# A change to a kernel

A Trainium2 kernel in raw Bass. Each change is traced through the code before it is run; then its result is given, and at the end why.

## The inputs

From the reference program:

~~~python
kernel_name = 'mk_gps_d2_gnn_r32_b6d010'
~~~

The reference program's inputs, by name, type and shape:

~~~text
x: float32 [625, 256]
src: int32 [20000]
dst: int32 [20000]
L0_gnn_W0: float32 [256, 256]
L0_gnn_a_src0: float32 [256]
L0_gnn_a_dst0: float32 [256]
L0_gnn_b0: float32 [256]
L0_gnn_W1: float32 [256, 256]
L0_gnn_a_src1: float32 [256]
L0_gnn_a_dst1: float32 [256]
L0_gnn_b1: float32 [256]
L0_gnn_W2: float32 [256, 256]
L0_gnn_a_src2: float32 [256]
L0_gnn_a_dst2: float32 [256]
L0_gnn_b2: float32 [256]
L0_gnn_gamma0: float32 [256]
L0_gnn_beta0: float32 [256]
L0_gnn_gamma1: float32 [256]
L0_gnn_beta1: float32 [256]
L0_mix_Wq: float32 [4, 256, 256]
L0_mix_Wk: float32 [4, 256, 256]
L0_mix_Wv: float32 [4, 256, 256]
L0_mix_Wo: float32 [4, 256, 256]
L0_mix_bo: float32 [4, 256]
L0_mix_ln1_g: float32 [4, 256]
L0_mix_ln1_b: float32 [4, 256]
L0_mix_W1: float32 [4, 256, 1024]
L0_mix_b1: float32 [4, 1024]
L0_mix_W2: float32 [4, 1024, 256]
L0_mix_b2: float32 [4, 256]
L0_mix_ln2_g: float32 [4, 256]
L0_mix_ln2_b: float32 [4, 256]
L0_ffn_Wg: float32 [8, 256]
L0_ffn_bg: float32 [8]
L0_ffn_W1: float32 [8, 1024, 256]
L0_ffn_b1: float32 [8, 1024]
L0_ffn_W2: float32 [8, 256, 1024]
L0_ffn_b2: float32 [8, 256]
L1_gnn_W_u: float32 [8, 256]
L1_gnn_b_u: float32 [8]
L1_gnn_W_v: float32 [8, 256]
L1_mix_Wq: float32 [256, 256]
L1_mix_Wk: float32 [256, 256]
L1_mix_Wv: float32 [256, 256]
L1_mix_Wm: float32 [256, 256]
L1_mix_W1: float32 [512, 512]
L1_mix_W2: float32 [512, 256]
L1_mix_g1: float32 [256]
L1_mix_b1: float32 [256]
L1_mix_g2: float32 [256]
L1_mix_b2: float32 [256]
L1_ffn_gate_w: float32 [256, 16]
L1_ffn_gate_b: float32 [16]
L1_ffn_w1: float32 [16, 256, 512]
L1_ffn_b1: float32 [16, 512]
L1_ffn_w2: float32 [16, 512, 256]
L1_ffn_b2: float32 [16, 256]
L1_ffn_gamma: float32 [256]
L1_ffn_beta: float32 [256]
~~~

## The kernel

This version passes the check below. Parts that the changes do not touch are left out, as marked.

~~~python
from contextlib import ExitStack
import concourse.bass as bass
from concourse import mybir
F32 = mybir.dt.float32
BF16 = mybir.dt.bfloat16
F16 = mybir.dt.float16
I32 = mybir.dt.int32
U32 = mybir.dt.uint32
ALU = mybir.AluOpType
ACT = mybir.ActivationFunctionType
AX = mybir.AxisListType
P = 128
N = 625
NT = 5
NP = NT * P
LAST = N - (NT - 1) * P
D = 256
KD = D // P
EDGES = 20000
EP = 125
ET = EDGES // EP
EG = 4
EGN = ET // EG
GAT = 3
# ... lines 25 to 27 left out
FF = 1024
# ... lines 29 to 62 left out
def build(nc, t):
    ctx = ExitStack()
    with ctx:
        def sb(name, shape, dt=F32):
            return ctx.enter_context(nc.sbuf_tensor(name, shape, dt))
        def sem(name):
            return ctx.enter_context(nc.semaphore(name))
# ... lines 70 to 78 left out
        x_mix = sb("x_mix", [P, NT, D])
        x_bias = sb("x_bias", [P, NT, D])
        normed = sb("normed", [P, NT, D])
# ... lines 82 to 88 left out
        present = sb("present", [1, NT * EGN])
        span_f = sb("span_f", [1, 2, NT])
        span_g = sb("span_g", [1, 1, NT])
        marked = sb("marked", [1, NT * EGN])
        group_f = sb("group_f", [1, EGN])
        group_r = sb("group_r", [1, EGN])
        zero_b = sb("zero_b", [EP, 512], BF16)
        span_i = sb("span_i", [1, 2, NT], I32)
# ... lines 97 to 144 left out
        both = sb("both", [P, NT, E1])
        before = sb("before", [P, NT + 1, E1])
# ... lines 147 to 173 left out
        xn_tok = gat_out[:, :, 0:D]
# ... lines 175 to 181 left out
        hid_chunk = flat(att_T[:])[:, 0:FF].rearrange("p (j n) -> p j n", n=P)
# ... lines 183 to 191 left out
        mps = ctx.enter_context(nc.psum_tensor("mps", [P, 6 * 512], F32))
        gps = ctx.enter_context(nc.psum_tensor("gps", [P, 2 * 512], F32))
        def bank(b, n=NP):
# ... lines 195 to 232 left out
        S = {n: sem("s_" + n) for n in names}
        block = ctx.enter_context(nc.Block())
        @block.sync
        def _(sp):
# ... lines 237 to 239 left out
            sp.dma_start(edge_i[:, 0, :], t["src"]).then_inc(S["edges_loaded"], 16)
# ... lines 241 to 252 left out
            sp.dma_start(rows[:], t["rows"].broadcast_to([P, NROW])).then_inc(S["rows_loaded"], 16)
            sp.dma_start(gat_w[:, :, :, 0:D], t["gat_w"]).then_inc(S["gatw_loaded"], 16)
            load_ff(0, t["ff_w1"][0], t["ff_w2"][0])
            sp.dma_start(a_rows, t["a_rows"].broadcast_to([P, GAT * 2 * D])).then_inc(S["arows_loaded"], 16)
            sp.dma_start(xs.rearrange("(c p) d -> p c d", p=P), zero_x[:, None, :].broadcast_to([P, CHUNKS, D]))\
              .then_inc(S["slots_written"], 16)
            sp.dma_start(ys.rearrange("(c p) d -> p c d", p=P), zero_x[:, None, :].broadcast_to([P, CHUNKS, D]))\
# ... lines 260 to 280 left out
            def moe(m, experts):
                sp.wait_ge(S["scattered"], 16 * 2 * NT * (m + 1))
# ... lines 283 to 288 left out
                for e in range(experts):
                    n = sp.value_load(chunk_i[0:1, e:e + 1], min_val=1, max_val=NT)
                    with sp.Fori(0, n):
                        sp.reg_add(no, no, 1)
                        sp.reg_add(written, written, 16)
                        sp.wait_ge(S["y_kept"], sp.snap(no))
                        here = sp.snap(at, min_val=0, max_val=(CHUNKS - 1) * P)
# ... lines 296 to 299 left out
                    elif m == 0 and e + 2 == E0:
                        load_ff(DEPTH + E0, t["mix1_w1"], t["mix1_w2"])
                    elif m == 1 and e + 4 < E1:
                        load_expert(e + 4)
# ... lines 304 to 309 stand in the diff
            load_expert(0)
            load_expert(2)
            moe(1, E1)
            sp.wait_ge(S["out_ready"], NT - 1)
            sp.dma_start(t["out"][0:(NT - 1) * P].rearrange("(t p) d -> p t d", p=P), normed[:, 0:NT - 1, :]).then_inc(S["stored"], 16)
            sp.wait_ge(S["out_ready"], NT)
            sp.dma_start(t["out"][(NT - 1) * P:N], normed[0:LAST, NT - 1, :]).then_inc(S["stored"], 16)
            sp.wait_ge(S["stored"], 32)
        @block.gpsimd
        def _(pool):
            steps = [0]
            def link(ins):
                steps[0] += 1
                ins.then_inc(S["pool_step"], 1)
                pool.wait_ge(S["pool_step"], steps[0])
# ... lines 325 to 332 left out
            pool.sem_inc(S["xpad_zero"], 1)
# ... lines 334 to 340 left out
            pool.iota(group_f[0:1, :], pattern=[[1, EGN]], base=1, channel_multiplier=0, allow_small_or_imprecise_dtypes=True)
            link(pool.memset(below[:], 1.0))
            pool.affine_select(out=below[:], in_=below[:], compare_op=ALU.is_gt, fill=0.0, base=0,
# ... lines 344 to 352 left out
            pool.memset(zero_b[:], 0.0)
# ... lines 354 to 359 left out
            for i in range(DEPTH):
# ... lines 361 to 366 left out
                pool.tensor_tensor(x_bias[:], x_mix[:], row("bo", i)[:, None, :].broadcast_to([P, NT, D]),
                                   ALU.add).then_inc(S["xbias_ready"], 1)
                if 1 <= i < GAT:
# ... lines 370 to 373 left out
                ins = pool.tensor_tensor(x_bias[:], x_mix[:], row("ff_b2", i)[:, None, :].broadcast_to([P, NT, D]), ALU.add)
                if i == DEPTH - 1:
                    link(ins)
                    pool.wait_ge(S["agg_kept"], GAT)
# ... lines 378 to 381 left out
            def exchange(m):
                pool.wait_ge(S["slots_written"], 32)
                pool.wait_ge(S["slots_ready"], m + 1)
                for s in range(2):
                    for i in range(NT):
                        n = P if i < NT - 1 else LAST
                        pool.indirect_dma_start(xs, bass.IndirectOffsetOnAxis(ap=slot_i[0:n, s, i:i + 1], axis=0), normed[0:n, i, :],
                                                None).then_inc(S["scattered"], 16)
# ... lines 390 to 393 left out
                for i in range(NT):
                    for s in range(2):
                        n = P if i < NT - 1 else LAST
                        pool.indirect_dma_start(picked[m][0:n, s, i, :], None, ys,
                                                bass.IndirectOffsetOnAxis(ap=slot_i[0:n, s, i:i + 1], axis=0)).then_inc(S["gathered%d" % i], 16)
# ... lines 399 to 403 left out
            pool.wait_ge(S["norm_ready"], LAYER2_NORM)
            pool.memset(xh[:, :, :, DH:DH + 1], 1.0)
            pool.tensor_copy(xh[:, :, :, 0:DH], xn_tok[:].rearrange("p t (c h) -> p t h c", h=HEADS)).then_inc(S["xh_ready"], 1)
# ... lines 407 to 413 left out
            pool.tensor_tensor(normed[:], normed[:], x_mix[:], ALU.add).then_inc(S["mix1_added"], 1)
# ... lines 415 to 420 left out
        def _(act):
            steps = [0]
            def link(ins):
                steps[0] += 1
                ins.then_inc(S["act_step"], 1)
                act.wait_ge(S["act_step"], steps[0])
# ... lines 427 to 451 left out
            def gat_sums(l):
                for i in range(NT):
                    act.wait_ge(S["agg_filled"], NT * l + i + 1)
                    act.activation(gat_out[:, i, :], gps[:, (i % 2) * 512:(i % 2) * 512 + D + 1], ACT.Copy).then_inc(S["agg_copied"], 1)
# ... lines 456 to 466 left out
            def gat_turn(l):
                for k in range(KD):
                    act.wait_ge(S["gatT_filled"], KD * l + k + 1)
                    act.activation(gat_pre[:, k, :], gps[:, 0:NP], ACT.Identity, bias=col("gat_b", l, k)).then_inc(S["gatT_kept"], 1)
# ... lines 471 to 509 left out
            def moe(m, experts, width):
# ... lines 511 to 519 left out
                Q = width // P // 4
# ... lines 521 to 530 left out
                for e in range(experts):
                    n = act.value_load(chunk_i[0:1, e:e + 1], min_val=1, max_val=NT)
                    with act.Fori(0, n):
                        act.wait_ge(S["x_turned"], act.snap(turned_no))
                        act.reg_add(turned_no, turned_no, 1)
                        copy_chunk()
                        for h in range(2):
                            act.reg_add(halves_no, halves_no, 1)
                            act.wait_ge(S["half_filled"], act.snap(halves_no))
# ... lines 540 to 543 left out
                            ins.then_inc(S["half_act"], 1)
# ... lines 545 to 561 left out
            def first_exponentials(h):
# ... lines 563 to 567 left out
                for i in range(NT):
                    ins = act.activation(head_prob[h % 2][:, i, :], gps[:, 0:NP], ACT.Exp, bias=su[:, i, h:h + 1])
                ins.then_inc(S["hr1_used"], 1)
            def second_exponentials(h):
                act.wait_ge(S["hr2_filled"], h + 1)
                for i in range(NT):
                    if h:
                        act.wait_ge(S["prob2_taken"], NT * (GAT + h - 1) + i + 1)
# ... lines 576 to 581 left out
            for h in range(1, HEADS + 1):
# ... lines 583 to 588 left out
                act.activation(head_T[:], mps[0:DH + 1, 0:NP], ACT.Copy).then_inc(S["hagg_kept"], 1)
            moe(1, E1, H1)
        @block.vector
        def _(dve):
            steps = [0]
            def link(ins):
                steps[0] += 1
                ins.then_inc(S["dve_step"], 1)
                dve.wait_ge(S["dve_step"], steps[0])
            norms, turns = [0], [0]
            def normalise(src, dst, stats_taken=False):
                norms[0] += 1
                if not stats_taken:
                    for i in range(NT):
                        ins = dve.bn_stats(stats[:, i, :], src[:, i, :])
# ... lines 604 to 608 left out
                for i in range(NT):
                    ins = dve.tensor_scalar(dst[:, i, :], src[:, i, :], mv[:, i, 0:1], rstd[:, i:i + 1],
                                            ALU.subtract, ALU.mult)
                return ins
            def normT_half(dst, g=None, b=None):
# ... lines 614 to 617 left out
                else:
                    ins = dve.tensor_scalar(dst, bank(4), g, b, ALU.mult, ALU.add)
# ... lines 620 to 622 left out
            link(dve.tensor_copy(edge_f[:], edge_i[:]))
            for b in range(NT):
                link(dve.tensor_scalar(in_block[:, b, :], edge_f[:, 1, :], float(P * b), None, ALU.is_ge))
                ins = dve.scalar_tensor_tensor(out=in_block[:, b, :], in0=edge_f[:, 1, :], scalar=float(P * (b + 1)),
# ... lines 627 to 653 stand in the diff
                first = dve.value_load(span_i[0:1, 0, b:b + 1], min_val=0, max_val=EGN - 1)
                last = dve.value_load(span_i[0:1, 1, b:b + 1], min_val=1, max_val=EGN)
                with dve.Fori(first, last) as g:
                    for u in range(2):
                        dve.reg_add(turn_no, turn_no, 1)
                        dve.wait_ge(S["hot_free"], dve.snap(turn_no))
                        for s in range(EG // 2):
                            c = bass.ds(g * EG + u * (EG // 2) + s, 1)
# ... lines 662 to 666 left out
                dve.tensor_copy(count_dst[:, b, :], gps[:, 0:NP])
                dve.tensor_scalar(no_edge[:, b, :], gps[:, 0:NP], 0.0, NOEDGE, ALU.is_equal, ALU.mult).then_inc(S["count_kept"], 1)
            dve.wait_ge(S["x_loaded"], 32)
            link(normalise(x_res, x_mix))
            dve.sem_inc(S["norm_ready"], 1)
            normT_half(gat_in[:, 0, :])
            def score_weights():
# ... lines 674 to 676 left out
                for l in range(GAT):
                    for n in range(2):
                        for k in range(KD):
                            s0 = ((l * 2 + n) * KD + k) * D
                            ins = dve.tensor_tensor_reduce(flat(hidden[:, 0:NT, :])[:, s0:s0 + D], gat_w[:, l, k, 0:D], a_rows[:, (2 * l + n) * D:(2 * l + n + 1) * D], 1.0, 0.0, ALU.mult,
                                                           ALU.add, gat_w[:, l, k, D + n:D + n + 1])
                ins.then_inc(S["gatw_ready"], 1)
            def gat_shift(l):
                dve.wait_ge(S["srow_filled"], l + 1)
                for i in range(NT):
                    ins = dve.tensor_tensor_reduce(unused[i], gps[:, 0:N], no_edge[:, i, 0:N], 1.0, NOEDGE * 2, ALU.add,
# ... lines 688 to 690 left out
                link(dve.scalar_tensor_tensor(out=score_max[:], in0=score_max[:], scalar=NOEDGE / 2, in1=score_max[:],
                                              op0=ALU.is_gt, op1=ALU.mult))
                link(dve.tensor_tensor(tiny[:, 0:NT], score_max[:], score[:, :, 1], ALU.add))
                link(dve.scalar_tensor_tensor(out=tiny2[:, 0:NT], in0=tiny[:, 0:NT], scalar=0.2, in1=tiny[:, 0:NT],
                                              op0=ALU.mult, op1=ALU.max))
                dve.tensor_tensor(shift[:, 0, :], score[:, :, 1], tiny2[:, 0:NT], ALU.subtract)
                dve.tensor_scalar(score2[:], score[:, :, 0], 0.2, None, ALU.mult)
                dve.scalar_tensor_tensor(out=shift[:, 1, :], in0=score[:, :, 1], scalar=0.2, in1=tiny2[:, 0:NT],
                                         op0=ALU.mult, op1=ALU.subtract).then_inc(S["shift_ready"], 1)
            def probabilities(n, p1, p2):
# ... lines 701 to 703 left out
                def counted(i):
                    dve.wait_ge(S["prob2_taken"], n + i + 1)
                    dve.scalar_tensor_tensor(out=p1[:, i, :], in0=p1[:, i, :], scalar=1.0, in1=count_src[:, i, :],
                                             op0=ALU.min, op1=ALU.mult).then_inc(S["prob_ready"], 1)
# ... lines 708 to 712 left out
            def gat_normalise(l):
# ... lines 714 to 716 left out
                dve.tensor_tensor(gat_out[:, :, 0:D], gat_out[:, :, 0:D], tiny2[:, 0:NT, None].broadcast_to([P, NT, D]),
                                  ALU.mult).then_inc(S["agg_kept"], 1)
            def gat_batchnorm(l):
# ... lines 720 to 729 left out
                link(dve.tensor_tensor(bn_scale[:], bn_rstd[:], cols[:, c:c + KD], ALU.mult))
                link(dve.tensor_tensor(bn_shift[:], bn_mv[:, :, 0], bn_scale[:], ALU.mult))
# ... lines 732 to 741 left out
            def residual(n, name, layer, out):
                dve.wait_ge(S["xbias_ready"], n)
                def add(i0, i1):
                    link(dve.tensor_tensor(out[:, i0:i1, :], tiles(mps[:, 0:NT * D])[:, i0:i1, :], x_bias[:, i0:i1, :], ALU.add))
                    return out
                stats_by_bank(name, layer, add)
                dve.sem_inc(S["x_updated"], 1)
            for i in range(DEPTH):
                link(normalise(x_mix, normed, stats_taken=i > 0))
# ... lines 751 to 756 stand in the diff
                    gat_normalise(i - 1)
                dve.wait_ge(S["qv_filled"], 2 * i + 1)
                heads = mps[:, 0:NT * D].rearrange("p (g c) -> p g c", c=DH)
                link(dve.tensor_reduce(q_max[:], heads, AX.X, ALU.max))
                qh = q_tok[:].rearrange("p t (g c) -> p (t g) c", c=DH)
                dve.tensor_tensor(qh, heads, q_max[:, :, None].broadcast_to([P, NT * HEADS, DH]),
                                  ALU.subtract).then_inc(S["q_shifted"], 1)
                dve.wait_ge(S["q_exped"], i + 1)
                link(dve.tensor_reduce(q_max[:], qh, AX.X, ALU.add))
                link(dve.reciprocal(q_inv[:], q_max[:]))
                dve.tensor_tensor(qh, qh, q_inv[:, :, None].broadcast_to([P, NT * HEADS, DH]), ALU.mult).then_inc(S["q_normed"], 1)
                for k in range(KD):
                    dve.wait_ge(S["k_filled"], KD * i + k + 1)
                    link(dve.tensor_reduce(k_top[:, k:k + 1], bank(2 * k, N), AX.X, ALU.max))
                    dve.tensor_scalar(k_max[:, k:k + 1], k_top[:, k:k + 1], -QK_SCALE, None, ALU.mult).then_inc(S["kmax_ready"], 1)
# ... lines 772 to 783 left out
                elif i < GAT:
                    gat_batchnorm(i - 1)
                dve.wait_ge(S["ctx_filled"], i + 1)
                for k in range(KD):
                    ins = dve.scalar_tensor_tensor(out=context[:, k, 0:P], in0=mps[:, k * 256:k * 256 + P], scalar=k_inv[:, k:k + 1],
                                                   in1=headmask[:], op0=ALU.mult, op1=ALU.mult)
# ... lines 790 to 794 left out
                residual(2 * i + 1, "proj_filled", i, x_mix)
                link(normalise(x_mix, normed, stats_taken=True))
                dve.sem_inc(S["norm_ready"], 1)
                normT_half(normed_T[:, 0, :], col("ln2_g", i, 0), col("ln2_b", i, 0))
                if i < GAT:
                    gat_shift(i)
                    probabilities(NT * i, prob, lambda j: prob2[:, (NT * i + j) % 2, :])
                residual(2 * i + 2, "down_filled", i, x_mix if i < DEPTH - 1 else x_res)
            def moe(m, experts, width, bias):
                link(normalise(x_res, normed, stats_taken=m == 0))
                dve.sem_inc(S["norm_ready"], 1)
# ... lines 806 to 808 left out
                link(dve.tensor_tensor(g, gps[:, 0:NT * experts].rearrange("p (t e) -> p t e", t=NT),
                                       row(bias, 0, experts)[:, None, :].broadcast_to([P, NT, experts]), ALU.add))
# ... lines 811 to 819 left out
                wide = lambda column: column[:, :, None].broadcast_to([P, NT, experts])
                expert_no = iota_f[:, None, 0:experts].broadcast_to([P, NT, experts])
# ... lines 822 to 826 left out
                dve.sem_inc(S["chosen_ready"], 1)
# ... lines 828 to 835 left out
                dve.sem_inc(S["comb_ready"], 1)
# ... lines 837 to 861 left out
                dve.sem_inc(S["slots_ready"], 1)
# ... lines 863 to 865 left out
                dve.sem_inc(S["moe_bias_kept"], 1)
                Q = width // P // 4
                def keep_turned(turn):
                    dve.wait_ge(S["x_turned"], turn)
                    dve.tensor_copy(xT_chunk, gps[:, 0:D].rearrange("p (k n) -> p k n", k=KD)).then_inc(S["xT_kept"], 1)
# ... lines 871 to 874 left out
                for e in range(experts):
                    n = dve.value_load(chunk_i[0:1, e:e + 1], min_val=1, max_val=NT)
                    with dve.Fori(0, n):
                        for h in range(2):
                            dve.reg_add(halves_no, halves_no, 1)
                            dve.wait_ge(S["half_filled"], dve.snap(halves_no))
# ... lines 881 to 885 left out
                            ins.then_inc(S["half_dve"], 1)
# ... lines 887 to 889 left out
                        dve.wait_ge(S["y_filled"], dve.snap(chunk_no))
                        c = dve.snap(at, min_val=0, max_val=(chunks_of(experts) - 1) * D)
                        dve.tensor_copy(y_all[m][:, bass.ds(c, D)], gps[:, 512:512 + D]).then_inc(S["y_kept"], 1)
                        dve.reg_add(at, at, D)
                for i in range(NT):
                    dve.wait_ge(S["gathered%d" % i], 32 * (m + 1))
# ... lines 896 to 908 left out
            dve.sem_inc(S["norm_ready"], 1)
# ... lines 910 to 920 left out
            dve.sem_inc(S["uv_ready"], 1)
# ... lines 922 to 926 left out
            dve.sem_inc(S["qk_min"], 1)
# ... lines 928 to 931 left out
            dve.sem_inc(S["qk_min"], 1)
# ... lines 933 to 937 left out
            dve.tensor_scalar(k_tok[:][:, NT - 1, :], k_tok[:][:, NT - 1, :], v_tok[:, NT - 1, 0, P:P + 1], None,
                              ALU.mult).then_inc(S["qk_ready"], 1)
# ... lines 940 to 956 left out
            for k in range(KD):
                c = k * (P + 4)
                ins = dve.tensor_tensor(q_tok[:, :, k * P:(k + 1) * P].rearrange("p t (h c) -> p t h c", c=DH),
                                        ps[:, :, c:c + P].rearrange("p t (h c) -> p t h c", c=DH),
                                        inv[:, :, k, :, None].broadcast_to([P, NT, 4, DH]), ALU.mult)
# ... lines 962 to 966 left out
            message = tiles(mps[:, 0:NT * D])
            stats_by_bank("proj_filled", DEPTH, lambda i0, i1: message)
            link(normalise(message, normed, stats_taken=True))
            dve.sem_inc(S["norm_ready"], 1)
# ... lines 971 to 974 left out
            link(dve.scalar_tensor_tensor(out=hmax[:], in0=hmax[:], scalar=NOEDGE / 2, in1=hmax[:], op0=ALU.is_gt, op1=ALU.mult))
            link(dve.tensor_tensor(hmax[:], hmax[:], sv[:], ALU.add))
            link(dve.scalar_tensor_tensor(out=hm_[:], in0=hmax[:], scalar=0.2, in1=hmax[:], op0=ALU.mult, op1=ALU.max))
            dve.tensor_tensor(hs1[:], sv[:], hm_[:], ALU.subtract)
            dve.tensor_scalar(su2[:], su[:], 0.2, None, ALU.mult)
            dve.scalar_tensor_tensor(out=hs2[:], in0=sv[:], scalar=0.2, in1=hm_[:], op0=ALU.mult, op1=ALU.subtract)\
               .then_inc(S["hshift_ready"], 1)
            def keep_head(h):
                dve.wait_ge(S["hT_filled"], h + 1)
                ps = mps[:, 1024 + 512 * (h % 2):1024 + 512 * (h % 2) + NT * (DH + 1)]
                dve.tensor_copy(head_sum[:, :, h, :], ps.rearrange("p (t c) -> p t c", t=NT)).then_inc(S["hT_kept"], 1)
            for h in range(HEADS):
                probabilities(NT * (GAT + h), head_prob[h % 2], lambda i: head_prob2[:, i, :])
                if h == 0:
                    dve.wait_ge(S["down_filled"], BANKS * (DEPTH + 1))
                    normalise(tiles(mps[:, 0:NT * D]), normed).then_inc(S["mix1_kept"], 1)
# ... lines 991 to 997 left out
            link(dve.tensor_tensor(head_sum[:, :, :, 0:DH], head_sum[:, :, :, 0:DH],
                                   tiny2[:].rearrange("p (t h) -> p t h", t=NT)[:, :, :, None].broadcast_to([P, NT, HEADS, DH]), ALU.mult))
            dve.wait_ge(S["mix1_added"], 1)
            by_head = lambda ap: ap.rearrange("p t (c h) -> p t h c", h=HEADS)
            link(dve.tensor_tensor(by_head(x_res[:]), head_sum[:, :, :, 0:DH], by_head(normed[:]), ALU.add))
# ... lines 1003 to 1008 left out
            for i in range(NT):
                ins = dve.scalar_tensor_tensor(out=normed[:, i, :], in0=x_mix[:, i, :], scalar=mv[:, i, 0:1], in1=row("gamma_out", 0),
                                               op0=ALU.subtract, op1=ALU.mult)
# ... lines 1012 to 1014 left out
            for i in range(NT):
                dve.scalar_tensor_tensor(out=normed[:, i, :], in0=normed[:, i, :], scalar=rstd[:, i:i + 1], in1=x_res[:, i, :],
                                         op0=ALU.mult, op1=ALU.add).then_inc(S["out_ready"], 1)
        @block.tensor
        def _(pe):
            turns = [0]
            def product(out, pairs):
                ins = None
                width = out.shape[-1]
                for c in range(0, width, 512):
                    w = min(512, width - c)
                    for n, (lhsT, rhs) in enumerate(pairs):
                        ins = pe.matmul(out[:, c:c + w], lhsT, rhs[:, c:c + w], start=(n == 0), stop=(n == len(pairs) - 1))
                return ins
            def turn(src, k, out):
# ... lines 1030 to 1038 stand in the diff
                    pe.wait_ge(S["normT_act"], n - 1)
                turn(src, 0, bank(4)).then_inc(S["normT_filled"], 1)
                turn(src, 1, bank(2)).then_inc(S["normT_filled"], 1)
            def norm_turned():
                pe.wait_ge(S["normT_dve"], turns[0])
                pe.wait_ge(S["normT_act"], turns[0])
            def part(src, k, i):
                return src[:, k, i * P:(i + 1) * P]
            def spread(column, out):
                for i in range(NT):
                    ins = pe.matmul(out[:, i * P:(i + 1) * P], column(i).broadcast_to([P, P]), ident[:], start=True, stop=True)
                return ins
            pe.wait_ge(S["consts_ready"], 1)
            pe.wait_ge(S["in_block_ready"], 1)
            blocks = in_block.rearrange("p b t -> p (b t)")
            for h in range(2):
# ... lines 1055 to 1061 stand in the diff
            def count_block(b):
                first = pe.value_load(span_i[0:1, 0, b:b + 1], min_val=0, max_val=EGN - 1)
                last = pe.value_load(span_i[0:1, 1, b:b + 1], min_val=1, max_val=EGN)
                if b:
                    pe.wait_ge(S["count_kept"], b)
                for c, w in ((0, 512), (512, P)):
                    pe.matmul(gps[:, c:c + w], zero_b[:, 0:P], zero_b[:, 0:w], start=True, stop=False, skip_group_check=True)
                with pe.Fori(first, last) as g:
                    for u in range(2):
                        pe.reg_add(turn_no, turn_no, 1)
                        pe.wait_ge(S["hot_ready"], pe.snap(turn_no))
                        for s in range(EG // 2):
                            for c, w in ((0, 512), (512, P)):
                                ins = pe.matmul(gps[:, c:c + w], hot_dst[:, u, s, :], hot_src[:, u, s, c:c + w],
                                                start=False, stop=False, skip_group_check=True)
                        ins.then_inc(S["hot_free"], 1)
                for c, w in ((0, 512), (512, P)):
                    ins = pe.matmul(gps[:, c:c + w], zero_b[:, 0:P], zero_b[:, 0:w], start=False, stop=True, skip_group_check=True)
                ins.then_inc(S["count_filled"], 1)
            def turn_counts():
                pe.wait_ge(S["shift_ready"], 1)
                for l in range(NT):
                    if l >= 2:
                        pe.wait_ge(S["countT_kept"], l - 1)
                    for b in range(NT):
# ... lines 1087 to 1093 stand in the diff
                else:
                    pe.wait_ge(S["gatw_ready"], 1)
                    pe.wait_ge(S["count_kept"], NT)
                for i in range(NT):
# ... lines 1098 to 1100 left out
                    product(gps[:, c:c + D + 2], [(part(gat_in, k, i), gat_w[:, l, k, :]) for k in range(KD)])\
                        .then_inc(S["h_filled"], 1)
                pe.wait_ge(S["h_kept"], NT * (l + 1))
                spread(lambda i: score[:, i, 0:1], gps[:, 0:NP]).then_inc(S["srow_filled"], 1)
            def gat_shifts(l):
                pe.wait_ge(S["shift_ready"], l + 1)
                spread(lambda i: shift[:, 0, i:i + 1], gps[:, 0:NP]).then_inc(S["r1_filled"], 1)
                spread(lambda i: shift[:, 1, i:i + 1], bank(4)).then_inc(S["r2_filled"], 1)
            def gat_sum(l):
                pe.wait_ge(S["prob_ready"], NT * (l + 1))
                for i in range(NT):
# ... lines 1112 to 1114 left out
                    product(gps[:, c:c + D + 1], [(part(prob, s, i), gat_h[:, s, :]) for s in range(NT)])\
                        .then_inc(S["agg_filled"], 1)
            def gat_turn(l, k):
# ... lines 1118 to 1120 left out
                turn(gat_out, k, gps[:, 0:NP]).then_inc(S["gatT_filled"], 1)
            def weight(w, n):
                return w[:, n * KD * D:(n + 1) * KD * D].rearrange("p (k d) -> p k d", k=KD)
            def tokens_by(src, w, c0, filled=None):
                for i in range(NT):
                    ins = product(mps[:, c0 + i * D:c0 + (i + 1) * D], [(part(src, k, i), w[:, k, :]) for k in range(KD)])
# ... lines 1127 to 1129 left out
            def up(u0, tiles_, srcs, w):
                for j in range(tiles_):
                    u = u0 + j
                    if u >= 2:
                        pe.wait_ge(S["up_kept"], u - 1)
                    product(bank(2 * (u % 2)), [(w[:, k, j * P:(j + 1) * P], src) for k, src in enumerate(srcs)])\
                        .then_inc(S["up_filled"], 1)
# ... lines 1137 to 1148 stand in the diff
                    pe.wait_ge(S["q_shifted" if m == 0 else "v_kept"], i + 1)
                    product(bank(2 * m), [(weight(w, 1)[:, k, m * P:(m + 1) * P], normed_T[:, k, :]) for k in range(KD)])\
                        .then_inc(S["k_filled"], 1)
                if i == 0:
                    count_block(1)
                elif i < GAT:
# ... lines 1155 to 1157 left out
                if 1 <= i < GAT:
# ... lines 1159 to 1162 left out
                for m, b in ((0, 2), (1, 4)):
                    if m:
                        pe.wait_ge(S["qT_dve"], i + 1)
                    for j in range(NT):
                        ins = pe.transpose(mps[:, b * 512 + j * P:b * 512 + (j + 1) * P], part(k_exp, m, j), ident[:])
# ... lines 1168 to 1173 left out
                for m in range(KD):
                    ins = product(mps[:, m * 256:m * 256 + P],
# ... lines 1176 to 1180 left out
                for m, b in ((0, 2), (1, 4)):
                    product(bank(b), [(context[:, m, 0:P], q_T[:, m, :])]).then_inc(S["att_filled"], 1)
                if i == 0:
                    count_block(4)
                pe.wait_ge(S["att_dve"], i + 1)
                pe.wait_ge(S["att_act"], i + 1)
# ... lines 1187 to 1193 stand in the diff
                up(8 * i, 4, srcs, wu)
                if i == 0:
                    turn_counts()
                if i < GAT:
                    gat_shifts(i)
                up(8 * i + 4, 4, srcs, wu[:, :, 4 * P:])
                pe.wait_ge(S["up_kept"], 8 * (i + 1))
                wd = expert_down(FF, i % 2)
                for j in range(NT):
                    ins = product(mps[:, j * D:(j + 1) * D], [(part(hidden, h, j), wd[:, h, :]) for h in range(FF // P)])
# ... lines 1204 to 1210 stand in the diff
                else:
                    pe.wait_ge(S["hT_kept"], HEADS)
                pe.wait_ge(S["small_loaded"], 16 * 5)
                w = gate_w[:, :, 0:E0] if m == 0 else gate_w[:, :, E0:E0 + E1]
                for i in range(NT):
                    ins = product(gps[:, i * experts:(i + 1) * experts], [(part(normed_T, k, i), w[:, k, :]) for k in range(KD)])
                ins.then_inc(S["gate_filled"], 1)
                pe.wait_ge(S["chosen_ready"], m + 1)
                pe.matmul(gps[:, 0:NT * experts], below[:], both[:, :, 0:experts],
                          start=True, stop=True)
                pe.matmul(gps[:, 512:512 + NT * experts], ones[:], both[:, :, 0:experts], start=True, stop=True)\
                    .then_inc(S["ranks_filled"], 1)
                pe.wait_ge(S["comb_ready"], m + 1)
                for i in range(NT):
                    ins = pe.transpose(mps[0:experts, 3 * 512 + i * P:3 * 512 + (i + 1) * P], comb[:, i, 0:experts], ident[:])
                ins.then_inc(S["combT_filled"], 1)
                pe.wait_ge(S["combT_kept"], m + 1)
                for i in range(NT):
                    ins = pe.matmul(mps[:, i * D:(i + 1) * D], comb_T[0:experts, i * P:(i + 1) * P], moe_b2[0:experts, m, :],
# ... lines 1230 to 1235 stand in the diff
                    pe.wait_ge(S["x_copied"], n)
                    for k in range(KD):
                        ins = pe.transpose(gps[:, k * P:(k + 1) * P], x_chunk[:, k * P:(k + 1) * P], ident[:])
                    ins.then_inc(S["x_turned"], 1)
                pe.reg_add(copied_no, copied_no, 1)
                turn_chunk(pe.snap(copied_no))
                pe.reg_add(kept_no, kept_no, 1)
                for e in range(experts):
# ... lines 1244 to 1249 left out
                    wu, wd = expert_up(width, u), expert_down(width, u)
                    n = pe.value_load(chunk_i[0:1, e:e + 1], min_val=1, max_val=NT)
                    with pe.Fori(0, n):
                        pe.wait_ge(S["xT_kept"], pe.snap(kept_no))
                        for h in range(2):
                            pe.reg_add(free_no, free_no, 1)
                            free = pe.snap(free_no)
                            pe.wait_ge(S["half_act"], free)
                            pe.wait_ge(S["half_dve"], free)
                            for q in range(2 * Q):
                                c = 1024 * h + 512 * (q // Q) + (q % Q) * P
                                ins = product(mps[:, c:c + P], [(wu[:, k, (2 * h * Q + q) * P:(2 * h * Q + q + 1) * P], xT_chunk[:, k, :])
                                                                for k in range(KD)])
                            ins.then_inc(S["half_filled"], 1)
                        pe.reg_add(copied_no, copied_no, 1)
                        turn_chunk(pe.snap(copied_no))
                        pe.reg_add(kept_no, kept_no, 1)
                        both_no = pe.snap(free_no) + 2
                        pe.wait_ge(S["half_act"], both_no)
                        pe.wait_ge(S["half_dve"], both_no)
                        product(gps[:, 512:512 + D], [(hid_chunk[:, j, :], wd[:, j, :]) for j in range(J)])\
                            .then_inc(S["y_filled"], 1)
            copied_no = pe.alloc_register("pe_copied")
            kept_no = pe.alloc_register("pe_kept")
            free_no = pe.alloc_register("pe_free")
            pe.sem_inc(S["half_act"], 2)
            pe.sem_inc(S["half_dve"], 2)
# ... lines 1277 to 1283 stand in the diff
            for i in range(NT):
                ins = product(gps[:, i * 16:(i + 1) * 16], [(part(normed_T, k, i), uv_w[:, k, :]) for k in range(KD)])
            ins.then_inc(S["uv_filled"], 1)
            def head_row(h):
# ... lines 1288 to 1291 left out
                spread(lambda i: su[:, i, h:h + 1], gps[:, 0:NP]).then_inc(S["hrow_filled"], 1)
            for m in range(KD):
                product(bank(2 * m), [(weight(w, 0)[:, k, m * P:(m + 1) * P], normed_T[:, k, :]) for k in range(KD)])\
# ... lines 1295 to 1303 left out
            for m in range(KD):
                ins = product(mps[:, m * 256:m * 256 + P + 1],
# ... lines 1306 to 1309 left out
            for i in range(NT):
                for m in range(KD):
                    c = i * 512 + m * (P + 4)
                    ins = product(mps[:, c:c + P + 4], [(part(q_T, m, i), context[:, m, :])])
# ... lines 1314 to 1316 left out
            turn(q_tok, 0, bank(4)).then_inc(S["qT_filled"], 1)
            turn(q_tok, 1, bank(2)).then_inc(S["qT_filled"], 1)
            head_row(5)
            pe.wait_ge(S["att_dve"], DEPTH + 1)
# ... lines 1321 to 1327 stand in the diff
            w1 = ff_w1[:, 0, :].rearrange("p (k h) -> p k h", k=4)
            w2 = ff_w2[:, 0, 0:4 * D].rearrange("p (k d) -> p k d", k=4)
            def head_shifts(h):
                pe.wait_ge(S["hr1_used"], h) if h else pe.wait_ge(S["hshift_ready"], 1)
                spread(lambda i: hs1[:, i, h:h + 1], gps[:, 0:NP]).then_inc(S["hr1_filled"], 1)
                if h:
                    pe.wait_ge(S["exp_ready"], NT * (GAT + h))
                spread(lambda i: hs2[:, i, h:h + 1], bank(4)).then_inc(S["hr2_filled"], 1)
            def head_aggregate(h):
# ... lines 1337 to 1340 left out
                for s in range(NT):
                    pe.wait_ge(S["prob_ready"], NT * (GAT + h) + s + 1)
                    for c, n in ((0, 512), (512, P)):
                        ins = pe.matmul(mps[0:DH + 1, c:c + n], xh[:, s, h, :], head_prob[h % 2][:, s, c:c + n],
                                        start=(s == 0), stop=(s == NT - 1))
                ins.then_inc(S["hagg_filled"], 1)
            def head_turn(h):
# ... lines 1348 to 1350 left out
                for i in range(NT):
                    c = 1024 + 512 * (h % 2) + i * (DH + 1)
                    ins = pe.transpose(mps[:, c:c + DH + 1], head_T[:, i * P:(i + 1) * P], ident[0:DH + 1, 0:DH + 1])
# ... lines 1354 to 1360 left out
            for j in range(NT):
                ins = product(mps[:, j * D:(j + 1) * D], [(part(hidden2, h, j), w2[:, h, :]) for h in range(4)])
# ... lines 1363 to 1373 left out
def kernel(**inputs):
# ... lines 1375 to 1384 left out
    arrays = {"x": a["x"], "src": a["src"].reshape(ET, EP).T, "dst": a["dst"].reshape(ET, EP).T}
# ... lines 1386 to 1432 left out
~~~

## The check

Each version is built for the chip and then run in the instruction-level simulator with its race detector on. The run must end, and the outputs must be finite and agree with the reference within bounds. A version can fail by a data race, a semaphore race, a deadlock, NaN or inf, wrong values, a read of memory that it has not written, or a refusal by the build. The simulator fills memory that was never written with NaN and refuses most reads of bytes that still belong to an earlier tile. The race detector takes semaphore waits and drains, with what follows from them, as order. Queue order serves between TensorE's matmuls and transposes, except in the row-tile case below; on another engine it does not order a compute instruction's write after an earlier compute instruction's read, whatever the distance. It also counts as data races, when nothing orders them, two engines on one PSUM bank and 32-partition quadrant, reads included; two matmuls from different row tiles of one tiling mode into one bank and quadrant; and two Pool instructions in which different Q7 cores both read or both write the same 16 partitions, the cores being counted from each operand's start partition. A wait on an engine's compute instruction covers its earlier compute instructions. Most reads of SBUF or PSUM bytes last written under another tensor's name are refused, padding included.

## Change 1, to the kernel above

~~~diff
--- before.py
+++ after.py
@@ -304,6 +304,7 @@
                 sp.wait_ge(S["slots_written"], sp.snap(written))
                 sp.sem_inc(S["expert_done"], 1)
             moe(0, E0)
+            sp.wait_ge(S["gathered%d" % (NT - 1)], 32)
             load_expert(1)
             load_expert(3)
             sp.wait_ge(S["down_filled"], BANKS * (DEPTH + 1))
@@ -627,27 +628,28 @@
                                                in1=in_block[:, b, :], op0=ALU.is_lt, op1=ALU.mult)
             link(ins)
             dve.sem_inc(S["in_block_ready"], 1)
-            dve.wait_ge(S["block_counts"], 1)
-            for h in range(2):
-                c = NT * ET // 2
-                ins = dve.tensor_reduce(present[0:1, h * c // EG:(h + 1) * c // EG],
-                                        gps[0:1, 512 * h:512 * h + c].rearrange("p (g s) -> p g s", s=EG), AX.X, ALU.add)
-            link(ins)
-            pr = present[:].rearrange("p (b g) -> p b g", b=NT)
-            gr = group_f[0:1, None, :].broadcast_to([1, NT, EGN])
-            link(dve.tensor_scalar(present[:], present[:], 0.0, None, ALU.is_gt))
-            link(dve.tensor_tensor(marked[:].rearrange("p (b g) -> p b g", b=NT), pr, gr, ALU.mult))
-            link(dve.tensor_reduce(span_f[:, 1, :], marked[:].rearrange("p (b g) -> p b g", b=NT), AX.X, ALU.max))
-            link(dve.tensor_scalar(group_r[:], group_f[:], -1.0, float(EGN + 1), ALU.mult, ALU.add))
-            link(dve.tensor_tensor(marked[:].rearrange("p (b g) -> p b g", b=NT), pr,
-                                   group_r[0:1, None, :].broadcast_to([1, NT, EGN]), ALU.mult))
-            link(dve.tensor_reduce(span_f[:, 0, :], marked[:].rearrange("p (b g) -> p b g", b=NT), AX.X, ALU.max))
-            link(dve.tensor_scalar(span_f[:, 0, :], span_f[:, 0, :], -1.0, float(EGN), ALU.mult, ALU.add))
-            link(dve.tensor_scalar(span_f[:, 0, :], span_f[:, 0, :], float(EGN - 1), None, ALU.min))
-            link(dve.tensor_scalar(span_g[:, 0, :], span_f[:, 0, :], 1.0, None, ALU.add))
-            link(dve.tensor_tensor(span_f[:, 1, :], span_f[:, 1, :], span_g[:, 0, :], ALU.max))
-            link(dve.tensor_copy(span_i[:], span_f[:]))
-            dve.sem_inc(S["span_ready"], 1)
+            def spans():
+                dve.wait_ge(S["block_counts"], 1)
+                for h in range(2):
+                    c = NT * ET // 2
+                    ins = dve.tensor_reduce(present[0:1, h * c // EG:(h + 1) * c // EG],
+                                            gps[0:1, 512 * h:512 * h + c].rearrange("p (g s) -> p g s", s=EG), AX.X, ALU.add)
+                link(ins)
+                pr = present[:].rearrange("p (b g) -> p b g", b=NT)
+                gr = group_f[0:1, None, :].broadcast_to([1, NT, EGN])
+                link(dve.tensor_scalar(present[:], present[:], 0.0, None, ALU.is_gt))
+                link(dve.tensor_tensor(marked[:].rearrange("p (b g) -> p b g", b=NT), pr, gr, ALU.mult))
+                link(dve.tensor_reduce(span_f[:, 1, :], marked[:].rearrange("p (b g) -> p b g", b=NT), AX.X, ALU.max))
+                link(dve.tensor_scalar(group_r[:], group_f[:], -1.0, float(EGN + 1), ALU.mult, ALU.add))
+                link(dve.tensor_tensor(marked[:].rearrange("p (b g) -> p b g", b=NT), pr,
+                                       group_r[0:1, None, :].broadcast_to([1, NT, EGN]), ALU.mult))
+                link(dve.tensor_reduce(span_f[:, 0, :], marked[:].rearrange("p (b g) -> p b g", b=NT), AX.X, ALU.max))
+                link(dve.tensor_scalar(span_f[:, 0, :], span_f[:, 0, :], -1.0, float(EGN), ALU.mult, ALU.add))
+                link(dve.tensor_scalar(span_f[:, 0, :], span_f[:, 0, :], float(EGN - 1), None, ALU.min))
+                link(dve.tensor_scalar(span_g[:, 0, :], span_f[:, 0, :], 1.0, None, ALU.add))
+                link(dve.tensor_tensor(span_f[:, 1, :], span_f[:, 1, :], span_g[:, 0, :], ALU.max))
+                link(dve.tensor_copy(span_i[:], span_f[:]))
+                dve.sem_inc(S["span_ready"], 1)
             turn_no = dve.alloc_register("dve_hot_turn")
             dve.reg_mov(turn_no, 0)
             def count_block(b):
@@ -751,6 +753,7 @@
                 dve.sem_inc(S["norm_ready"], 1)
                 normT_half(normed_T[:, 0, :], col("ln1_g", i, 0), col("ln1_b", i, 0))
                 if i == 0:
+                    spans()
                     count_block(0)
                     score_weights()
                 else:
@@ -1030,9 +1033,13 @@
                 for i in range(NT):
                     ins = pe.transpose(out[:, i * P:(i + 1) * P], src[:, i, k * P:(k + 1) * P], ident[:])
                 return ins
-            def turn_norm(src):
+            def keep_warm(n):
+                for _ in range(n):
+                    pe.matmul(mps[:, 5 * 512:6 * 512], zero_b[:, 0:P], zero_b[:], start=True, stop=True)
+            def turn_norm(src, warm=0):
                 turns[0] += 1
                 n = turns[0]
+                keep_warm(warm)
                 pe.wait_ge(S["norm_ready"], n)
                 if n > 1:
                     pe.wait_ge(S["normT_dve"], n - 1)
@@ -1055,7 +1062,6 @@
                 c = NT * ET // 2
                 ins = pe.matmul(gps[0:1, 512 * h:512 * h + c], ones[0:EP, 0:1], blocks[:, h * c:(h + 1) * c], start=True, stop=True)
             ins.then_inc(S["block_counts"], 1)
-            pe.wait_ge(S["span_ready"], 1)
             pe.sem_inc(S["hot_free"], 2)
             turn_no = pe.alloc_register("pe_hot_turn")
             pe.reg_mov(turn_no, 0)
@@ -1087,7 +1093,7 @@
                         ins = pe.transpose(count_bank(l)[:, b * P:(b + 1) * P], count_dst[:, b, l * P:(l + 1) * P], ident[:])
                     ins.then_inc(S["countT_filled"], 1)
                 pe.wait_ge(S["countT_kept"], NT)
-            turn_norm(x_mix)
+            turn_norm(x_mix, warm=7)
             def gat_scores(l):
                 if l > 0:
                     pe.wait_ge(S["gatin_ready"], KD * l)
@@ -1137,12 +1143,13 @@
             for i in range(DEPTH):
                 if i >= 1:
                     gat_sum(i - 1)
-                turn_norm(normed)
+                turn_norm(normed, warm=12 if i == 0 else 0)
                 norm_turned()
                 pe.wait_ge(S["mixw_loaded"], 16 * (i + 1))
                 w = mix_w
                 tokens_by(normed_T, weight(w, 0), 0).then_inc(S["qv_filled"], 1)
                 if i == 0:
+                    pe.wait_ge(S["span_ready"], 1)
                     count_block(0)
                 tokens_by(normed_T, weight(w, 2), 3 * 512).then_inc(S["qv_filled"], 1)
                 for m in range(KD):
@@ -1187,7 +1194,7 @@
                 tokens_by(att_T, weight(w, 3), 0, "proj_filled")
                 if i < GAT:
                     gat_scores(i)
-                turn_norm(normed)
+                turn_norm(normed, warm=6 if i < GAT else 20)
                 norm_turned()
                 pe.wait_ge(S["ffw_loaded%d" % (i % 2)], 32 * (i // 2 + 1))
                 srcs, wu = [normed_T[:, k, :] for k in range(KD)], expert_up(FF, i % 2)
@@ -1204,7 +1211,7 @@
                     if j % 2 or j == NT - 1:
                         ins.then_inc(S["down_filled"], 1)
             def moe(m, experts, width):
-                turn_norm(normed)
+                turn_norm(normed, warm=18 if m == 0 else 30)
                 norm_turned()
                 if m == 0:
                     pe.wait_ge(S["agg_kept"], GAT)
@@ -1230,6 +1237,8 @@
                                     start=True, stop=True)
                 ins.then_inc(S["moe_bias_filled"], 1)
                 pe.wait_ge(S["moe_bias_kept"], m + 1)
+                pe.wait_ge(S["scattered"], 16 * 2 * NT * (m + 1))
+                keep_warm(7)
                 J = width // P
                 Q = J // 4
                 def turn_chunk(n):
@@ -1277,7 +1286,8 @@
             for r in (copied_no, kept_no, free_no):
                 pe.reg_mov(r, 0)
             moe(0, E0, H0)
-            turn_norm(xn_tok)
+            pe.wait_ge(S["gathered%d" % (NT - 1)], 32)
+            turn_norm(xn_tok, warm=18)
             norm_turned()
             pe.wait_ge(S["mixw_loaded"], 16 * (DEPTH + 1))
             w = mix_w
@@ -1321,7 +1331,7 @@
             pe.wait_ge(S["att_act"], DEPTH + 1)
             tokens_by(att_T, weight(w, 3), 0, "proj_filled")
             head_row(6)
-            turn_norm(normed)
+            turn_norm(normed, warm=8)
             head_row(7)
             norm_turned()
             pe.wait_ge(S["ffw_loaded0"], 32 * ((DEPTH + E0) // 2 + 1))
~~~

### Trace

1. The hunks, in order:
 - SP: a wait on `gathered4` >= 32 after `moe(0, E0)`.
 - DVE: the span computation, with its `block_counts` wait, becomes `spans()`.
 - DVE: `spans()` is called at i == 0, after the second `normT_half`.
 - PE: new `keep_warm(n)` writes `mps[:, 5*512:6*512]` from `zero_b`. `turn_norm` calls it before its waits.
 - PE: the `span_ready` wait leaves the start and reappears before `count_block(0)`.
 - PE: warm counts are 7, 12, 6/20, 18/30, 18 and 8 at the `turn_norm` calls.
 - PE in `moe`: a `scattered` wait and `keep_warm(7)` after the `moe_bias_kept` wait.
 - PE after `moe(0)`: a `gathered4` wait.

2. SP wait. `gathered4` receives 16 for each of s = 0 and 1 in exchange 0, so 32 in all; DVE itself waits for `32 * (m + 1)`. Could SP wait here for something that needs SP's later loads? The gathers of exchange 0 need the y chunks, which SP writes inside `moe(0, E0)`, already issued before this wait. `load_expert(1)` and `load_expert(3)` come later and serve work after `moe(0)`. No cycle shows in the printed lines.

3. Moved `spans()`. The DVE order is now: `in_block_ready` inc, `normalise(x_res, x_mix)`, `norm_ready` 1, `normT_half(gat_in)`, `normalise(x_mix, normed)`, `norm_ready` 2, `normT_half(normed_T)`, `spans()`, `count_block(0)`. PE goes from the block-count matmuls to turn 1, turn 2, `norm_turned`, `tokens_by(..., 0)`, then the wait on `span_ready`. Does DVE need anything from PE beyond that wait before it increments `span_ready`? It needs normT_filled and `block_counts`, both issued earlier. That leaves no cycle.

4. The block counts lie in `gps[0:1, 0:400]` and `gps[0:1, 512:912]`. Can PE overwrite them before `spans()` has read them? Turns 1 and 2 write `mps` only, `tokens_by` writes `mps` 0..1279, and the first `gps` write is `count_block(0)`, after `span_ready`. `hot_free` is raised by 2 earlier, but DVE consumes it only in its own `count_block(0)`, after `spans()`. `value_load` on PE also stays after `span_ready`. This closes. The reader of `in_block` is PE's matmul. DVE formerly waited for it at once; now only the `x_mix` and statistics writes precede a PE wait. Where `in_block` lies is left out, so nothing is concluded.

5. Legality of the warm matmuls. Output is [128, 512] fp32, 2048 bytes, exactly one bank. The stationary operand is `zero_b[:, 0:P]`, [125, 128] bf16, and the moving one is [125, 512] bf16. That matches the 512-column limit. `zero_b` is memset on Pool; the `consts_ready` increment is among left-out lines, so its order against that memset is not visible.

6. Who else uses bank 5? The `mps` tensor has 3072 columns, six banks. The k-transposes write `mps[:, b * 512 + j * P : ...]` for b = 4, j up to 4, that is columns 2048 to 2687. `turn(src, 0, bank(4))` writes `out[:, i * P:(i + 1) * P]` for i = 0..4: with NP = 640, that is columns 2048 to 2687. The fifth block, columns 2560 to 2687, is in bank 5. So `bank(4)` spans banks 4 and 5, and `keep_warm` hits its last 128 columns.

7. First trip, turn 1: `turn_norm(x_mix, warm=7)`. Seven matmuls write columns 2560..3071 before `norm_ready` >= 1. Nothing has used `mps` yet, since the block counts are in `gps`. Then PE waits, writes `bank(4)` with then_inc `normT_filled`, and `bank(2)` likewise. TensorE writes land in issue order per the Trainium skill's PSUM page, so the warm writes precede the transposes. Turn 1 is sound.

8. Second trip, turn 2: `turn_norm(normed, warm=12 if i == 0 else 0)`. Between turns 1 and 2 on PE there are only function definitions, and `gat_sum` is skipped at i = 0. Inside, the order is `turns[0] += 1`, `n = 2`, `keep_warm(12)`, then `pe.wait_ge(S["norm_ready"], 2)`, then `pe.wait_ge(S["normT_dve"], 1)`. These two waits are what formerly kept PE off `bank(4)` until DVE had read it. Does any wait before the twelve matmuls do the same? The last wait PE passed is `norm_ready` >= 1, raised before DVE's `normT_half(gat_in[:, 0, :])`. So no.

9. DVE's side of that moment. `normT_half` reads `bank(4)` into `gat_in[:, 0, :]` after `normT_filled`. The printed branch is `dve.tensor_scalar(dst, bank(4), g, b, ...)`; the branch without g is left out but serves the same half, since the turned tile 0 has no other place. It reads up to column 2687. PE's warm matmuls to bank 5 follow the transposes at once, so they are unordered with this read: the same bank, all four quadrants. The Trainium skill's PSUM page states that a TensorE write together with a VectorE read on one bank and quadrant is a collision. Beyond the collision, `start=True` overwrites columns 2560..2687 with zeros, so `gat_in` for tokens 512 to 624 could read as zero.

10. Later places. At the FFN turn PE has passed `att_dve` and `att_act`, which follow the `bank(2)` and `bank(4)` reads of the attention result. In `moe`, `keep_warm(7)` comes after `moe_bias_kept`; combT at columns 1536..2175 stays outside bank 5. The warm matmuls in `moe(0)` and the final turn follow `down_filled` or gather waits. The `scattered` wait on PE needs slots that DVE produces without PE's later work. These are secondary to step 8.

11. Weighing. The unordered write and read of bank 5 at turn 2 exists on every schedule, as PE has no wait between the turn-1 transposes and the twelve matmuls. Zeroed features would follow it, but the race detector meets the pair first. No deadlock was found in the moved `span_ready` chain. The forecast is a data race on PSUM bank 5 between PE's warm matmuls and DVE's read of `bank(4)`.

Verdict before the run: it fails with a data race (chance of passing: 3 in 100).

### Result

The version failed with a data race.

~~~text
PsumBankConflict: PSUM bank conflict (core 0): DVE READ(mps) and the earlier PE WRITE(mps) both use PSUM bank 5, partitions 0-31, and nothing orders them: the earlier instruction is PE instruction #31 and engine DVE is only synchronized with PE instructions through #14.
Prior Instruction I-5560 :  PE Matmult out=[dt.float32@mps_set+2560:[[3072, 128], [1, 512]]] in=[dt.bfloat16@zero_b_set:[[512, 125], [1, 512]], dt.bfloat16@zero_b_set:[[512, 125], [1, 128]]] start_tensor_calc=True stop_tensor_calc=True tile_size=(128, 128) tile_position=(0, 0) 
Current Instruction I-2771 : DVE TensorCopy wait:S[s_normT_filled]>=1 out=[dt.float32@gat_in_set:[[1280, 128], [1, 640]]] in=[dt.float32@mps_set+2048:[[3072, 128], [1, 640]]]  update:S[s_normT_dve]++1
~~~

## Trying a fix

Steps 8 and 9 found this. PE instruction #31 is the last of turn 2's twelve warm matmuls (`mps_set+2560`, bank 5); DVE's TensorCopy from `mps_set+2048` into `gat_in` is ordered only through #14, the last transpose into `bank(4)`. The `normT_dve` wait must precede `keep_warm(warm)`.

~~~diff
--- before.py
+++ after.py
@@ -1040,8 +1040,9 @@
                 turns[0] += 1
                 n = turns[0]
+                if n > 1:
+                    pe.wait_ge(S["normT_dve"], n - 1)
                 keep_warm(warm)
                 pe.wait_ge(S["norm_ready"], n)
                 if n > 1:
-                    pe.wait_ge(S["normT_dve"], n - 1)
                     pe.wait_ge(S["normT_act"], n - 1)
                 turn(src, 0, bank(4)).then_inc(S["normT_filled"], 1)
~~~

The TensorCopy raises `normT_dve`, so the twelve matmuls now follow its read, while they still precede the `norm_ready` wait. DVE turns half n - 1 before it raises `norm_ready` n, so the moved wait closes no cycle. Other warm sites follow `att_dve`, `norm_turned()` or `prob_ready` waits. The remaining risk is an unprinted reader of bank 5, or an alias of `in_block` that the moved `spans()` exposes. Passing is likely. Chance of passing: 83 in 100.

The patched version passed the check.

The run confirms that the moved wait removes the reported race and that no other fault shows; the patched version was not run on a chip. The patch cures the fault and gives up only the overlap of the warm matmuls with DVE's copy. "Other warm sites follow `att_dve`, `norm_turned()` or `prob_ready` waits" is false for turn 1: its seven follow none of these and need none, as nothing has used `mps` yet.

## Why change 1 failed

The rule that decides is in the Trainium skill's PSUM page and in the check: a TensorE write and a VectorE read on one bank and quadrant must be ordered. Before the change, `normT_dve` >= n - 1 stood ahead of the first new write of `bank(4)`, and so of its columns in bank 5. The page reports PSUM_COLLISION and wrong read data on trn2, so a run on the chip would be harmed when the two overlap.

The trace in hindsight. The forecast was right and so was its cause. Step 6 and step 8 decided it. Step 10 is false where it says that the warm matmuls in `moe(0)` "follow `down_filled` or gather waits": in the printed lines PE increments `down_filled` and does not wait on it. Before those of `turn_norm` in `moe(0)`, the nearest printed PE wait is `up_kept` >= 8 * (i + 1). Step 9 leaned on a left-out branch of `normT_half`; the message shows it as a TensorCopy of 640 columns into `gat_in`. The doubts about `zero_b` in step 5 and `in_block` in step 4 were not settled by the failure; the patched version passes with both as the change left them, so the simulator bears them out, and likewise the moved `spans()` of steps 3 and 4.

To carry over. When filler matmuls are put ahead of a function's waits, compute from start and width every bank that an operand touches: `bank(4)` runs 128 columns into bank 5. For each bank and 32-partition quadrant that the filler shares with another engine's read or write, check that a wait orders that access before the filler, or the filler before that access.
